# Layer-2 attention: SBUF start offsets of the xl2, et2, base and g2 tiles, and the column split of the aggregation matmuls

A Trainium2 kernel in raw Bass, reviewed for correctness before it was run.

## The reference

~~~python
import numpy as np
import jax
import jax.numpy as jnp
def _softmax(x, axis=-1):
    return jax.nn.softmax(x, axis=axis)
def _gelu(x):
    return jax.nn.gelu(x, approximate=True)
def _silu(x):
    return jax.nn.silu(x)
def _sigmoid(x):
    return jax.nn.sigmoid(x)
def _layernorm(x, axis=-1, eps=1e-05):
    m = jnp.mean(x, axis=axis, keepdims=True)
    v = jnp.var(x, axis=axis, keepdims=True)
    return (x - m) / jnp.sqrt(v + eps)
def _scatter_add(tgt, idx, src, axis=0):
    return tgt.at[idx].add(src)
def _segment_sum(src, seg, n):
    return jax.ops.segment_sum(src, seg, n)
kernel_name = 'mk_gnn_resnorm_d2_gnn_r8_5178b4'
def setup_inputs(seed: int=0):
    np.random.seed(seed)
    _w = jnp.asarray
    def _rec_inputs():
        import jax
        import jax.numpy as jnp
        _gk = jax.random.key(seed)
        x = -0.000364 + 1 * jax.random.normal(jax.random.fold_in(_gk, 1), (1250, 768), jnp.float32)
        _s = jax.random.randint(jax.random.fold_in(_gk, 2), (10000,), 0, 1250, jnp.int32)
        _d = jax.random.randint(jax.random.fold_in(_gk, 3), (10000,), 0, 1250, jnp.int32)
        _loop = jnp.arange(1250, dtype=jnp.int32)
        src = jnp.concatenate([_s, _d, _loop])
        dst = jnp.concatenate([_d, _s, _loop])
        _o = jnp.argsort(dst, stable=True)
        src = src[_o]
        dst = dst[_o]
        return (x, src, dst)
    x, src, dst = _rec_inputs()
    def _L0_gnn_setup():
        import jax, jax.numpy as jnp
        import numpy as np
        N = 2500
        DEG = 16
        E = N * DEG
        H = 12
        DIN = 64
        DOUT = 64
        NEG_SLOPE = 0.2
        key = jax.random.key(seed)
        k_h, k_src, k_w, k_al, k_ar, k_wr = jax.random.split(key, 6)
        std = 1.414 * np.sqrt(2.0 / (DIN + DOUT))
        h = jax.random.normal(k_h, (N, H * DIN), dtype=jnp.float32)
        src = jax.random.randint(k_src, (E,), 0, N, dtype=jnp.int64)
        dst = jnp.repeat(jnp.arange(N, dtype=jnp.int64), DEG)
        W = jax.random.normal(k_w, (DOUT, DIN), dtype=jnp.float32) * std
        attn_l = jax.random.normal(k_al, (1, H, DOUT), dtype=jnp.float32) * std
        attn_r = jax.random.normal(k_ar, (1, H, DOUT), dtype=jnp.float32) * std
        W_res = jax.random.normal(k_wr, (DOUT, DIN), dtype=jnp.float32) * std
        return {'h': h, 'src': src, 'dst': dst, 'W': W, 'attn_l': attn_l, 'attn_r': attn_r, 'W_res': W_res}
    _L0_gnn_all = _L0_gnn_setup()
    _L0_gnn_in = {k: v for k, v in _L0_gnn_all.items() if k in ('W', 'attn_l', 'attn_r', 'W_res')}
    del _L0_gnn_all
    def _L1_gnn_setup():
        import jax, jax.numpy as jnp
        import numpy as np
        N_NODES = 2500
        N_EDGES = 20000
        IN_DIM = 768
        HID = 256
        HEADS = 4
        OUT_DIM = 768
        LN_EPS = 1e-05
        def _add_self_loops(edge_index, n):
            loop = jnp.arange(n, dtype=edge_index.dtype)
            return jnp.concatenate([edge_index, jnp.stack([loop, loop])], axis=1)
        def gat_conv(x, edge_index, W, a_src, a_dst, bias, heads, out_ch, concat):
            n = x.shape[0]
            ei = _add_self_loops(edge_index, n)
            src, dst = (ei[0], ei[1])
            xl = (x @ W).reshape(n, heads, out_ch)
            alpha_src = jnp.einsum('nhc,hc->nh', xl, a_src)
            alpha_dst = jnp.einsum('nhc,hc->nh', xl, a_dst)
            e = jax.nn.leaky_relu(alpha_src[src] + alpha_dst[dst], 0.2)
            m = jax.ops.segment_max(e, dst, num_segments=n)
            e = jnp.exp(e - m[dst])
            s = jax.ops.segment_sum(e, dst, num_segments=n)
            alpha = e / (s[dst] + 1e-16)
            msg = xl[src] * alpha[:, :, None]
            out = jax.ops.segment_sum(msg, dst, num_segments=n)
            out = out.reshape(n, heads * out_ch) if concat else out.mean(axis=1)
            return out + bias
        def layer_norm(x, g, b):
            mu = jnp.mean(x, axis=-1, keepdims=True)
            var = jnp.var(x, axis=-1, keepdims=True)
            return (x - mu) * jax.lax.rsqrt(var + LN_EPS) * g + b
        key = jax.random.key(seed)
        ks = jax.random.split(key, 16)
        s = 0.02
        HC = HID * HEADS
        return {'x': jax.random.normal(ks[0], (N_NODES, IN_DIM), jnp.float32), 'edge_index': jax.random.randint(ks[1], (2, N_EDGES), 0, N_NODES, jnp.int64 if jax.config.jax_enable_x64 else jnp.int32), 'W1': jax.random.normal(ks[2], (IN_DIM, HC), jnp.float32) * s, 'a_src1': jax.random.normal(ks[3], (HEADS, HID), jnp.float32) * s, 'a_dst1': jax.random.normal(ks[4], (HEADS, HID), jnp.float32) * s, 'b1': jnp.zeros((HC,), jnp.float32), 'g1': jnp.ones((HC,), jnp.float32), 'be1': jnp.zeros((HC,), jnp.float32), 'Wr1': jax.random.normal(ks[5], (IN_DIM, HC), jnp.float32) * s, 'br1': jnp.zeros((HC,), jnp.float32), 'W2': jax.random.normal(ks[6], (HC, OUT_DIM), jnp.float32) * s, 'a_src2': jax.random.normal(ks[7], (1, OUT_DIM), jnp.float32) * s, 'a_dst2': jax.random.normal(ks[8], (1, OUT_DIM), jnp.float32) * s, 'b2': jnp.zeros((OUT_DIM,), jnp.float32), 'g2': jnp.ones((OUT_DIM,), jnp.float32), 'be2': jnp.zeros((OUT_DIM,), jnp.float32), 'Wr2': jax.random.normal(ks[9], (HC, OUT_DIM), jnp.float32) * s, 'br2': jnp.zeros((OUT_DIM,), jnp.float32)}
    _L1_gnn_all = _L1_gnn_setup()
    _L1_gnn_in = {k: v for k, v in _L1_gnn_all.items() if k in ('W1', 'a_src1', 'a_dst1', 'b1', 'g1', 'be1', 'Wr1', 'br1', 'W2', 'a_src2', 'a_dst2', 'b2', 'g2', 'be2', 'Wr2', 'br2')}
    del _L1_gnn_all
    return {'x': x, 'src': src, 'dst': dst, 'L0_gnn_W': _L0_gnn_in['W'], 'L0_gnn_attn_l': _L0_gnn_in['attn_l'], 'L0_gnn_attn_r': _L0_gnn_in['attn_r'], 'L0_gnn_W_res': _L0_gnn_in['W_res'], 'L1_gnn_W1': _L1_gnn_in['W1'], 'L1_gnn_a_src1': _L1_gnn_in['a_src1'], 'L1_gnn_a_dst1': _L1_gnn_in['a_dst1'], 'L1_gnn_b1': _L1_gnn_in['b1'], 'L1_gnn_g1': _L1_gnn_in['g1'], 'L1_gnn_be1': _L1_gnn_in['be1'], 'L1_gnn_Wr1': _L1_gnn_in['Wr1'], 'L1_gnn_br1': _L1_gnn_in['br1'], 'L1_gnn_W2': _L1_gnn_in['W2'], 'L1_gnn_a_src2': _L1_gnn_in['a_src2'], 'L1_gnn_a_dst2': _L1_gnn_in['a_dst2'], 'L1_gnn_b2': _L1_gnn_in['b2'], 'L1_gnn_g2': _L1_gnn_in['g2'], 'L1_gnn_be2': _L1_gnn_in['be2'], 'L1_gnn_Wr2': _L1_gnn_in['Wr2'], 'L1_gnn_br2': _L1_gnn_in['br2']}
def reference(x, src, dst, L0_gnn_W, L0_gnn_attn_l, L0_gnn_attn_r, L0_gnn_W_res, L1_gnn_W1, L1_gnn_a_src1, L1_gnn_a_dst1, L1_gnn_b1, L1_gnn_g1, L1_gnn_be1, L1_gnn_Wr1, L1_gnn_br1, L1_gnn_W2, L1_gnn_a_src2, L1_gnn_a_dst2, L1_gnn_b2, L1_gnn_g2, L1_gnn_be2, L1_gnn_Wr2, L1_gnn_br2):
    import jax
    import jax.numpy as jnp
    def _L0_gnn_ref(h, src, dst, W, attn_l, attn_r, W_res):
        import jax, jax.numpy as jnp
        import numpy as np
        N = 2500
        DEG = 16
        E = N * DEG
        H = 12
        DIN = 64
        DOUT = 64
        NEG_SLOPE = 0.2
        n = h.shape[0]
        hv = h.reshape(n, H, DIN)
        ft = jnp.einsum('nhd,od->nho', hv, W)
        a1 = jnp.sum(ft * attn_l, axis=-1)
        a2 = jnp.sum(ft * attn_r, axis=-1)
        e = jax.nn.leaky_relu(a1[src] + a2[dst], negative_slope=NEG_SLOPE)
        m = jax.ops.segment_max(e, dst, num_segments=n)
        m = jnp.where(jnp.isfinite(m), m, 0.0)
        w = jnp.exp(e - m[dst])
        denom = jax.ops.segment_sum(w, dst, num_segments=n)
        alpha = w / jnp.maximum(denom[dst], 1e-16)
        msg = alpha[:, :, None] * ft[src]
        agg = jax.ops.segment_sum(msg, dst, num_segments=n)
        res = jnp.einsum('nhd,od->nho', hv, W_res)
        out = jax.nn.relu((agg + res).reshape(n, H * DOUT))
        return out
    def _L1_gnn_ref(x, edge_index, W1, a_src1, a_dst1, b1, g1, be1, Wr1, br1, W2, a_src2, a_dst2, b2, g2, be2, Wr2, br2):
        import jax, jax.numpy as jnp
        import numpy as np
        N_NODES = 2500
        N_EDGES = 20000
        IN_DIM = 768
        HID = 256
        HEADS = 4
        OUT_DIM = 768
        LN_EPS = 1e-05
        def _add_self_loops(edge_index, n):
            loop = jnp.arange(n, dtype=edge_index.dtype)
            return jnp.concatenate([edge_index, jnp.stack([loop, loop])], axis=1)
        def gat_conv(x, edge_index, W, a_src, a_dst, bias, heads, out_ch, concat):
            n = x.shape[0]
            ei = _add_self_loops(edge_index, n)
            src, dst = (ei[0], ei[1])
            xl = (x @ W).reshape(n, heads, out_ch)
            alpha_src = jnp.einsum('nhc,hc->nh', xl, a_src)
            alpha_dst = jnp.einsum('nhc,hc->nh', xl, a_dst)
            e = jax.nn.leaky_relu(alpha_src[src] + alpha_dst[dst], 0.2)
            m = jax.ops.segment_max(e, dst, num_segments=n)
            e = jnp.exp(e - m[dst])
            s = jax.ops.segment_sum(e, dst, num_segments=n)
            alpha = e / (s[dst] + 1e-16)
            msg = xl[src] * alpha[:, :, None]
            out = jax.ops.segment_sum(msg, dst, num_segments=n)
            out = out.reshape(n, heads * out_ch) if concat else out.mean(axis=1)
            return out + bias
        def layer_norm(x, g, b):
            mu = jnp.mean(x, axis=-1, keepdims=True)
            var = jnp.var(x, axis=-1, keepdims=True)
            return (x - mu) * jax.lax.rsqrt(var + LN_EPS) * g + b
        h0 = x
        h = gat_conv(x, edge_index, W1, a_src1, a_dst1, b1, HEADS, HID, True)
        h = layer_norm(h, g1, be1)
        h = jax.nn.relu(h)
        h = h + (h0 @ Wr1 + br1)
        h1 = h
        h = gat_conv(h, edge_index, W2, a_src2, a_dst2, b2, 1, OUT_DIM, False)
        h = layer_norm(h, g2, be2)
        h = h + (h1 @ Wr2 + br2)
        return h
    edge_index = jnp.stack([src, dst])
    x = _layernorm(x + _L0_gnn_ref(x, src, dst, L0_gnn_W, L0_gnn_attn_l, L0_gnn_attn_r, L0_gnn_W_res), axis=-1)
    x = _layernorm(x + _L1_gnn_ref(x, edge_index, L1_gnn_W1, L1_gnn_a_src1, L1_gnn_a_dst1, L1_gnn_b1, L1_gnn_g1, L1_gnn_be1, L1_gnn_Wr1, L1_gnn_br1, L1_gnn_W2, L1_gnn_a_src2, L1_gnn_a_dst2, L1_gnn_b2, L1_gnn_g2, L1_gnn_be2, L1_gnn_Wr2, L1_gnn_br2), axis=-1)
    return x
_drawn_inputs = setup_inputs
def setup_inputs(seed=0):
    import zlib
    import numpy as np
    out = dict(_drawn_inputs(seed))
    spreads = {'L1_gnn_b1': (0.0, 0.1),
     'L1_gnn_g1': (1.0, 0.2),
     'L1_gnn_be1': (0.0, 0.1),
     'L1_gnn_br1': (0.0, 0.1),
     'L1_gnn_b2': (0.0, 0.1),
     'L1_gnn_g2': (1.0, 0.2),
     'L1_gnn_be2': (0.0, 0.1),
     'L1_gnn_br2': (0.0, 0.1)}
    factors = {}
    for name, (base, spread) in spreads.items():
        noise = np.random.default_rng([zlib.crc32(name.encode()), seed]).standard_normal(out[name].shape)
        drawn = base * np.exp(spread * noise) if base else spread * noise
        out[name] = jnp.asarray(drawn.astype(out[name].dtype))
    for name, factor in factors.items():
        out[name] = (out[name] * factor).astype(out[name].dtype)
    return out
~~~

## The kernel before

This version passed the check below.

Parts that the change does not touch are left out, as marked.

~~~python
from contextlib import ExitStack
import concourse.bass as bass
from concourse import mybir
F32 = mybir.dt.float32
F32R = mybir.dt.float32r
BF16 = mybir.dt.bfloat16
F16 = mybir.dt.float16
I32 = mybir.dt.int32
U16 = mybir.dt.uint16
ALU = mybir.AluOpType
ACT = mybir.ActivationFunctionType
AX = mybir.AxisListType.X
P = 128
BANK = 512
NO_EDGE_FACTOR = 1.0e29
FAR_BELOW = -1.0e38
WHOLE = 2.0 ** 23
MIN_CEILING = 1.0e29
MAX_FLOOR = -1.0e29
SLOPE = 0.2
LN_EPS = 1e-5
LN_TINY = 2.0 ** -60
def gnn_kernel(nc, x, src, dst, W0, attn_l, attn_r, Wres, W1, a_src1, a_dst1, b1, g1, be1, Wr1, br1,
               W2, a_src2, a_dst2, b2, g2, be2, Wr2, br2, out):
    N, D = x.shape
    E = src.shape[0]
# ... lines 27 to 29 left out
    HC = H1 * C1
    NT = (N + P - 1) // P
    KT = D // P
    KH = HC // P
    EP = 125
    ET = E // EP
# ... lines 36 to 38 left out
    last_rows = rows[-1]
    pieces = [(c, min(BANK, N - c)) for c in range(0, N, BANK)]
    NP = len(pieces)
    def tiles_of(piece):
        c, w = pieces[piece]
        return range(c // P, (c + w + P - 1) // P)
    RING = 8
    GT = 5
    GROUPS = ET // GT
    WIN = 48
    KEPT = GROUPS - 1
    HT = NT // 2
    assert GROUPS * GT == ET and GROUPS % 2 == 0 and NT % 2 == 0 and NT * WIN <= BANK
    x1_dram = nc.dram_tensor("x1_spill", (N, D), F32, kind="Internal").ap()
    base_dram = nc.dram_tensor("base_spill", (N, D), F32, kind="Internal").ap()
    rows_dram = nc.dram_tensor("rows_spill", (2, H0, N), F32, kind="Internal").ap()
    res_dram = nc.dram_tensor("res_spill", (N, D), F32, kind="Internal").ap()
    rows1_dram = nc.dram_tensor("rows1_spill", (2, H1, N), F32, kind="Internal").ap()
    rows2_dram = nc.dram_tensor("rows2_spill", (2, N), F32, kind="Internal").ap()
    lc_dram = nc.dram_tensor("lc_spill", (N, N), F32, kind="Internal").ap()
    res1_dram = nc.dram_tensor("res1_spill", (N, HC), F32, kind="Internal").ap()
    with ExitStack() as ctx:
        def sbuf(name, free, dt=F32, parts=P):
            return ctx.enter_context(nc.sbuf_tensor(name, [parts] + list(free), dt))
        def sem(name):
            return ctx.enter_context(nc.semaphore(name))
# ... lines 65 to 69 left out
        diag_ln = sbuf("diag_ln", [NT])
        row_max = sbuf("row_max", [RING])
        recip0 = sbuf("recip0", [2, H0])
        den0 = sbuf("den0", [NT, H0])
# ... lines 74 to 80 left out
        psum = ctx.enter_context(nc.psum_tensor("psum", [P, 8, BANK], F32))
# ... lines 82 to 84 left out
        def region(name, words):
# ... lines 86 to 88 left out
            return regions.enter_context(nc.sbuf_tensor(name, [P, words], F32))
        LC2 = region("LC", NT * N)
        LC = LC2[:, 0:NT * N].rearrange("p (a b) -> p a b", a=NT)
        row_words = region("rowbuf", 2 * N)
        rows_flat = row_words[:, 0:2 * N]
        rowbuf = rows_flat.rearrange("p (a b) -> p a b", a=2)
        colbuf = region("colbuf", 3 * BANK)
        R1 = region("R1", RING * N + NT * 2 * H0)
        R2 = region("R2", NT * HC + 2 * NT)
        ET_LINE = 16
        R3 = region("R3", 2 * NT * D + ET_LINE)
        def overlay(stack, *places):
            made, at = [], 0
            for name, reg, start, shape in places:
                start += region_at[reg]
                assert start % 8 == 0 and start >= at
                if start > at:
                    stack.enter_context(nc.sbuf_tensor(f"{name}_before", [P, start - at], F32))
                words = (shape[0] * shape[1] + 7) // 8 * 8
                t = stack.enter_context(nc.sbuf_tensor(name, [P, words], F32R))
                made.append(t[:, 0:shape[0] * shape[1]].rearrange("p (a b) -> p a b", a=shape[0]))
                at = start + words
            return made
        banks = [psum[:, b, :] for b in range(8)]
# ... lines 113 to 129 left out
        CT = LC
        edge_at = [0]
        def edge_view(shape, dt=F32, parts=P):
            ap = view(R1, edge_at[0], shape, dt, parts)
            n = 1
            for size in shape:
                n *= size
            edge_at[0] += n if dt in (F32, I32) else (n + 1) // 2
            assert edge_at[0] <= RING * N
            return ap
        HOT = 2 * GT
        edge_rows = [(0, P), (P, ET - P)]
        iota_h = edge_view([N], F16)
        PROJ, KG, XW = C0 + 2, KT // 2, 2 * P
        RHS_AT = NT * D + 4 * P
        hot_at = [RHS_AT + KT * PROJ + j * (NT * WIN // 2) for j in range(GT + 1)]
        assert hot_at[GT] <= NT * (D + XW)
        hot_cell = [edge_view([NT * WIN], BF16, EP) for _ in range(GT)]
        hot_cell += [view(R2, at, [NT * WIN], BF16, EP) for at in hot_at[0:GT]]
        PAIR = 2 * GT
        hot_rows = [edge_view([P, PAIR], BF16, EP) for _ in range(2)]
        iota_rows = edge_view([P, PAIR], F16, EP)
        assert PAIR % 2 == 0 and ET % PAIR == 0
        zeros = edge_view([BANK], BF16, EP)
        src_row = edge_view([ET], F16, EP)
        src_cell, dst_rel = (edge_view([ET], F32, EP) for _ in range(2))
# ... lines 156 to 162 left out
        groups_i = edge_view([GT * EP], I32, GROUPS)
        assert iota_at <= 4 * N and edge_at[0] >= 6 * N
        hot_full = [edge_view([N], BF16, EP) for _ in range(2)]
        hot_part = [edge_view([2 * P], BF16, EP) for _ in range(2)]
# ... lines 167 to 169 left out
        group_ends = edge_view([3], F32, GROUPS)
        x_in = view(R2, 0, [NT, D])
        xT = view(R3, 0, [KT, N])
        acc0 = view(R3, NT * D, [NT, D])
        W0_twice = view(R2, NT * D, [2, C0], F32, C0)
        Wres_twice = view(R2, NT * D + P, [2, C0], F32, C0)
        attn_in = view(R2, NT * D + 2 * P, [C0], F32, 2 * H0)
        attnT = view(R2, NT * D + 3 * P, [2 * H0], F32, C0)
        HG = 2 * KG
        rhs = view(R2, RHS_AT, [KT, PROJ])
        assert KG * PROJ <= BANK and 4 * P + KT * PROJ <= NT * XW
        ring = view(R1, 0, [RING, N])
        RING0, SETS0 = 4, 3
        row_bufs0 = [[rowbuf[:, 0, :], rowbuf[:, 1, :]]]
        row_bufs0 += [[ring[:, at, :], ring[:, at + 1, :]] for at in range(RING0, RING, 2)]
        exp_bufs0 = [view(R3, b * NT * XW, [NT, XW]) for b in range(3)] + [view(R2, NT * D, [NT, XW])]
        assert 3 * NT * XW <= NT * D and NT * (D + XW) <= R2.shape[1] and len(row_bufs0) == SETS0
        rowsT = view(rows_flat, 0, [2, N], F32, HG)
        rowsT_late = [view(colbuf, at, [BANK], F32, HG) for at in (0, 2 * BANK)]
        late_rows = {1: NP, 4: NP + 1, 6: NP + 2}
        aggT = view(colbuf, BANK, [2, XW])
        att_part0 = view(R1, RING * N, [NT, 2 * H0])
        turn0 = [psum[:, 3 * b:3 * b + 3, :].rearrange("p a b -> p (a b)")[:, 0:NT * P].rearrange(
            "p (s d) -> p s d", s=NT) for b in range(2)]
# ... lines 194 to 197 left out
        x0 = [view(rows_flat, b * D, [D]) for b in range(X0 - X0_LATE)]
        x0 += [view(R2, (NT - 2) * HC + b * D, [D]) for b in range(X0_LATE)]
        assert (X0 - X0_LATE) * D <= 2 * N and NT * D <= (NT - 2) * HC and X0_LATE * D <= 2 * HC
        BLOCKS1, WBUFS1 = 2 * H1, 3
        w1_words = KT * C1
        HALF_LINE = 8
        w1_at = [(HALF_LINE, HALF_LINE + w1_words), (HALF_LINE + 2 * w1_words, RING0 * N + 2 * w1_words),
                 (RING0 * N, RING0 * N + w1_words)]
        w1_raw = [view(R1, lo, [KT, C1]) for hi, lo in w1_at]
        br1_at = [HALF_LINE + 3 * w1_words, RING0 * N + 3 * w1_words]
        b1_b = view(rows_flat, 2 * N - HC, [HC])
        xl1 = view(R2, 0, [NT, H1, C1])
        h_buf = view(R2, 0, [NT, HC])
        a1_b = [view(colbuf, 0, [2, C1])] + [view(rows_flat, b * 2 * C1, [2, C1]) for b in range(2)]
        assert HC + 4 * C1 <= 2 * N and HC + N <= 2 * N
        br1_b = [view(R1, at, [C1]) for at in br1_at]
        RES1 = 4
        res1 = [view(colbuf, (2 + b) * C1, [C1]) for b in range(RES1)]
        rowsT1 = view(rows_flat, 0, [N], F32, H1)
        assert br1_at[0] + C1 <= RING0 * N and br1_at[1] + C1 <= RING * N and (2 + RES1) * C1 <= colbuf.shape[1]
        RING1 = 4
        junk1 = view(R1, RING * N, [C1], BF16)
        junk_loop = view(R1, RING * N + C1 // 2, [P], BF16)
        ring1 = view(R1, RING1 * N, [RING1, N])
        row_bufs1 = [[rowbuf[:, 0, :], rowbuf[:, 1, :]], [ring[:, 0, :], ring[:, 1, :]]]
        turn1 = turn0
        acc1 = [psum[:, 6 + b, 0:C1] for b in range(2)]
        res1_at = [2 * N + 4 + b * HC for b in range(2)]
        res1_back = [view(R1, at, [HC]) for at in res1_at]
        vecs1 = view(R3, 0, [2, HC])
        assert res1_at[1] + HC <= RING1 * N
        w2_words = 2 * D
        region_of = {"LC": LC2, "rowbuf": row_words, "colbuf": colbuf, "R1": R1, "R2": R2, "R3": R3}
        w2_at = [("R3", 2 * HC), ("R3", 2 * HC + w2_words), ("rowbuf", 0), ("colbuf", 0)]
        w2_at += [("LC", j * w2_words) for j in range(4)]
        wr2_at = [("LC", (4 + j) * w2_words) for j in range(4)]
        wr2_at += [("R1", RING1 * N + j * w2_words) for j in range(3)] + [("R3", 2 * NT * C1)]
        W2_EARLY = 4
        xl2_at = [("R1", j * D) for j in range(3)]
        xl2_at += [("R3", 2 * NT * C1 + w2_words + j * D) for j in range(4)] + [("R3", 4 * NT * C1 + 4 * HC)]
        xl2_at += [("R1", at) for at in res1_at]
        assert len(w2_at) == len(wr2_at) == KH and len(xl2_at) == NT and 8 * w2_words <= NT * N
        assert 2 * HC + 2 * w2_words <= 2 * NT * C1 and w2_words <= colbuf.shape[1]
        w2_raw, wr2_raw = ([view(region_of[name], at + D, [D]) for name, at in places] for places in (w2_at, wr2_at))
        xl2 = [view(region_of[name], at, [D]) for name, at in xl2_at]
        junk2 = view(R3, 2 * NT * C1 + w2_words + 4 * D, [D], BF16)
        a2_b = [view(R3, s * D, [D]) for s in range(2)]
        br2_b, be2_b, b2_b = (view(R3, 2 * N + s * D, [D]) for s in range(3))
        x1_back = [view(colbuf, b * D, [D]) for b in range(2)]
        rowsT2 = view(rows_flat, 0, [2, N], F32, 1)
        ring2 = view(R3, 0, [RING1, N])
        assert 2 * D <= 2 * N and 5 * D <= RING1 * N + D and RING1 * N <= 2 * NT * C1
        y_bufs = [view(R3, 2 * NT * C1 + b * D, [D]) for b in range(2)] + x1_back
        BASE_TILES = 3
        et2_at = [("R3", 2 * NT * C1 + w2_words + 4 * D + p * NT * P) for p in range(2)]
        et2_at += [("R1", RING1 * N + p * NT * P) for p in range(2)]
        base_at = RING1 * N + 2 * NT * P
        base_sb = [view(R1, base_at + b * D, [D]) for b in range(BASE_TILES)]
        g2_b = view(R3, 4 * NT * C1 + 2 * HC, [D])
        assert et2_at[1][1] + NT * P <= 4 * NT * C1 + 2 * HC and base_at + BASE_TILES * D <= RING * N
        turn2 = turn0[0]
        acc2 = [psum[:, 4 + 2 * b:6 + 2 * b, :].rearrange("p a b -> p (a b)")[:, 0:D] for b in range(2)]
        halves = [(0, BANK), (BANK, D - BANK)]
        regions.close()
        with ExitStack() as layer1:
            w1_places = sorted((at, f"w1_{part}_{b}") for b in range(WBUFS1)
                               for at, part in zip(w1_at[b], ("hi", "lo")))
            w1_tiles = overlay(layer1, *[(name, "R1", at, [KT, C1]) for at, name in w1_places],
                               ("x1T_hi", "R3", 0, [NT * KT, P]), ("x1T_lo", "R3", NT * D, [NT * KT, P]))
        w1_made = {name: tile for (at, name), tile in zip(w1_places, w1_tiles)}
        w1_hi, w1_lo = ([w1_made[f"w1_{part}_{b}"] for b in range(WBUFS1)] for part in ("hi", "lo"))
        x1T_hi, x1T_lo = w1_tiles[2 * WBUFS1:]
        with ExitStack() as attention1:
            xl_hi_even, xl_lo_even, xl_hi_odd, xl_lo_odd, et_hi_0, et_lo_0, et_hi_1, et_lo_1 = overlay(
                attention1, *[(f"xl_{name}", "R3", b * NT * C1, [NT, C1]) for b, name in enumerate(
                    ("hi_even", "lo_even", "hi_odd", "lo_odd"))],
                *[(f"et_{name}", "R3", 4 * NT * C1 + ET_LINE + b * NT * P, [NT, P]) for b, name in enumerate(
                    ("hi_0", "lo_0", "hi_1", "lo_1"))])
        xl_hi, xl_lo = [xl_hi_even, xl_hi_odd], [xl_lo_even, xl_lo_odd]
        et_hi, et_lo = [et_hi_0, et_hi_1], [et_lo_0, et_lo_1]
        assert 4 * NT * C1 + 4 * NT * P <= 2 * NT * D and ET_LINE <= R3.shape[1] - 2 * NT * D
        region_order = {name: n for n, name in enumerate(("LC", "rowbuf", "colbuf", "R1", "R2", "R3"))}
        places2 = [(f"w2_{part}_{k}", w2_at[k][0], w2_at[k][1] + p * D, [1, D])
                   for k in range(KH) for p, part in enumerate(("hi", "lo"))]
        places2 += [(f"wr2_{part}_{k}", wr2_at[k][0], wr2_at[k][1] + p * D, [1, D])
                    for k in range(KH) for p, part in enumerate(("hi", "lo"))]
        places2 += [(f"xl2_lo_{i}", name, at, [1, D]) for i, (name, at) in enumerate(xl2_at)]
        places2 += [(f"h1T_{part}_{b}", "R3", 4 * NT * C1 + (2 * b + p) * HC, [KH, P])
                    for b in range(2) for p, part in enumerate(("hi", "lo"))]
        places2.sort(key=lambda place: (region_order[place[1]], place[2]))
        with ExitStack() as products2:
            made2 = {place[0]: tile for place, tile in zip(places2, overlay(products2, *places2))}
        w2_hi, w2_lo = ([made2[f"w2_{part}_{k}"][:, 0, :] for k in range(KH)] for part in ("hi", "lo"))
        wr2_hi, wr2_lo = ([made2[f"wr2_{part}_{k}"][:, 0, :] for k in range(KH)] for part in ("hi", "lo"))
        xl2_lo = [made2[f"xl2_lo_{i}"][:, 0, :] for i in range(NT)]
        h1T_hi, h1T_lo = ([made2[f"h1T_{part}_{b}"] for b in range(2)] for part in ("hi", "lo"))
        tiles2 = overlay(
            ctx, *[(f"et2_{part}_1", *et2_at[2 + p], [NT, P]) for p, part in enumerate(("hi", "lo"))],
            *[(f"xl2_hi_{i}", "R2", i * HC, [1, D]) for i in range(NT)],
            *[(f"et2_{part}_0", *et2_at[p], [NT, P]) for p, part in enumerate(("hi", "lo"))])
        et2_hi, et2_lo = ([tiles2[NT + 2 + p], tiles2[p]] for p in range(2))
        xl2_hi = [tile[:, 0, :] for tile in tiles2[2:NT + 2]]
        class S:
            pass
        S.edges_in, S.w_in, S.x_in = (sem(n) for n in ("edges_in", "w_in", "x_in"))
        S.x0_in = [sem(f"x0_in_{b}") for b in range(X0)]
        S.w1_in = [sem(f"w1_in_{b}") for b in range(WBUFS1)]
        S.a1_in = [sem("a1_in_0"), sem("a1_in_1")]
        S.br1_in = [sem(f"br1_in_{b}") for b in range(2)]
        S.vecs1_in = sem("vecs1_in")
        S.x1_out = [sem(f"x1_out_{b}") for b in range(3)]
        S.res1_out = [sem(f"res1_out_{b}") for b in range(RES1)]
        S.res1_in = [sem(f"res1_in_{b}") for b in range(2)]
        S.w2_in = [sem("w2_in_early"), sem("w2_in_even"), sem("w2_in_odd")]
        S.wr2_in, S.vecs2_in, S.bias2_in, S.row2_in = (sem(n) for n in ("wr2_in", "vecs2_in", "bias2_in", "row2_in"))
        S.lc_out, S.lc_in = sem("lc_out"), [sem(f"lc_in_{b}") for b in range(3)]
        S.x1_back = [sem(f"x1_back_{b}") for b in range(2)]
        S.base_out = [sem(f"base_out_{b}") for b in range(2)]
        S.base_in = [sem(f"base_in_{b}") for b in range(BASE_TILES)]
        S.y_out = [sem(f"y_out_{b}") for b in range(4)]
        S.const, S.prep, S.edges_turned = (sem(n) for n in ("const", "prep", "edges_turned"))
        CONST_IOTA, CONST_EARLY, CONST_LOOPS = 2, 11, 13
        S.cleared, S.groups_in = sem("cleared"), sem("groups_in")
        S.win_hot, S.win_free, S.win_added = (sem(n) for n in (
            "win_hot_ready", "win_hot_free", "win_sum_added"))
        S.win_kept = sem("win_rest_kept")
        S.all_hot, S.all_free, S.all_sum, S.all_kept, S.counted = (sem(n) for n in (
            "all_hot_ready", "all_hot_free", "all_sum_ready", "all_sum_kept", "edges_counted"))
        S.w_turned, S.attnT, S.rhs_w, S.wa, S.rhs, S.x_turned, S.xT, S.ft_sum, S.ft = (sem(n) for n in (
            "w_turned", "attnT", "rhs_w", "wa", "rhs", "x_turned", "xT", "ft_sum", "ft"))
        S.diag, S.counts_turned, S.lc_ln, S.lc = (sem(n) for n in (
            "diag", "counts_turned", "lc_ln", "lc"))
        S.rows_turned, S.rowsT, S.rows_out, S.res_out, S.terms0 = (sem(n) for n in (
            "rows_turned", "rowsT", "rows_out", "res_out", "terms0"))
        S.row_in = [sem(f"row_in_{b}") for b in range(SETS0)]
# ... lines 333 to 338 left out
        DIAG_EXP, DIAG_SHIFTED, DIAG_WHOLE, DIAG_LN = NT + 1, NT + 2, NT + 3, NT + 4
# ... lines 340 to 357 left out
        U = NT // 2
# ... lines 359 to 376 left out
        TURNS = 2 * NT - 1
        def recips1(r):
            h, i = divmod(r, NT)
            return 12 * h + 2 * min(i // 2, HT - 1) + (2 if i == NT - 1 else 0)
        def side_bank(use):
            return banks[3] if use % 2 else banks[7]
# ... lines 383 to 392 left out
        order1 += [(b, i) for i in range(NT) for b in (BLOCKS1 - 2, BLOCKS1 - 1)]
        at1 = {step: p for p, step in enumerate(order1)}
        XLS1 = H1 * NT
        assert len(at1) == BLOCKS1 * NT and all(b < H1 for b, i in order1[:XLS1])
        turn_after1 = {(1, i): i + 1 for i in range(NT - 3)}
        turn_after1[(2, NT - 3)] = NT - 2
# ... lines 399 to 403 left out
        LOOPS_EXP, LOOPS_LN = 31, 50
        dots_after1 = {p: 1 + p % 2 for p in range(XLS1, XLS1 + 11)}
        assert DOTS1_EARLY + sum(dots_after1.values()) >= XLS1
        def block_done1(b):
            return at1[(b, NT - 1)] + 1
# ... lines 409 to 424 left out
        def slot1(r):
            return ring1[:, r % RING1, :]
        step_tile2 = list(range(NT)) + [NT - 2, NT - 1] + list(range(NT - 2))
        step_turn2 = list(range(NT)) + [NT - 2, NT - 1] + list(range(NT, 2 * NT - 2))
        TURNS2 = 2 * NT - 2
        assert all(v % 2 == u % 2 for v, u in enumerate(step_turn2))
        def turned_ahead2(v):
            return v < 2 * NT and step_turn2[v] not in step_turn2[:v]
        def cols_of(tiles):
            at, places = 0, []
            for i in tiles:
                places.append((at, rows[i]))
                at += rows[i]
            return places
        def window_psum(half):
            return banks[4 * half][:, 0:NT * WIN].rearrange("p (i w) -> p i w", w=WIN)
        all_sum = [[banks[0], banks[1], banks[2]], [banks[4], banks[5], banks[6]]]
        PREP_EDGES_F, PREP_MAX, PREP_CLIP, PREP_ENDS = 4, 6, 7, 8
        PREP_SRC, PREP_PARTS, PREP_BASE_I, PREP_BEHIND, PREP_WIDEST, PREP_BASE, PREP_REL, PREP_CELL = 9, 11, 13, 14, 15, 17, 18, 19
        def sync_program(e):
# ... lines 445 to 470 left out
            def load_w1(b):
                weights, at = (W1, b) if b < H1 else (Wr1, b - H1)
                if b >= WBUFS1:
                    e.wait_ge(S.gemm1, block_done1(b - WBUFS1))
                e.dma_start(w1_raw[b % WBUFS1], weights[:, at * C1:(at + 1) * C1].rearrange(
                    "(k p) c -> p k c", p=P)).then_inc(S.w1_in[b % WBUFS1], 16)
            def load_a1(h):
# ... lines 478 to 640 left out
            load_lc(range(4, 6), 1)
            e.dma_start(g2_b, spread(g2)).then_inc(S.vecs2_in, 16)
            for b in range(2):
                e.wait_ge(S.base_out[b], 16 * U)
# ... lines 645 to 696 left out
        SEGMENTS = [range(0, 3), range(3, GT)]
        COUNTS = len(SEGMENTS) * GROUPS
        W_COUNTS, FIRST_COUNTS, TURN_COUNTS = 2, 8, 26
# ... lines 700 to 705 left out
        def pe_program(e):
# ... lines 707 to 847 left out
            def turn_agg0(n):
# ... lines 849 to 852 left out
                if n >= 1:
                    e.wait_ge(S.agg_kept, n)
                for j, (at, m) in enumerate(cols_of(unit_tiles0(n))):
                    last = e.matmul(banks[7][0:m, j * P:(j + 1) * P], aggT[:, b, at:at + m], w0_diag[:, :],
                                    start=True, stop=True)
                last.then_inc(S.agg_turned, 1)
# ... lines 859 to 878 left out
            def gemm1(p):
# ... lines 880 to 892 left out
                else:
                    steps = [(k, part) for k in range(KT) for part in (parts[0], parts[2], parts[1])]
                for n, (k, (xs, ws)) in enumerate(steps):
                    if n == (2 * KT if w_late else KT if x_late else 0):
                        e.wait_ge(S.w1_lo, split_order1.index(b) + 1)
                    if n == (2 * KT if x_late else 0):
                        e.wait_ge(S.x1T_lo, i + 1)
                    last = e.matmul(gemm_bank1(p)[0:m, 0:C1], xs[:, i * KT + k, 0:m], ws[b % WBUFS1][:, k, :],
                                    start=(n == 0), stop=(n == len(steps) - 1))
                last.then_inc(S.gemm1, 1)
# ... lines 903 to 919 left out
            use0(UNITS0 - 1, range(HT, NT))
            for p, step in enumerate(order1):
                gemm1(p)
                if p == 0:
                    turn_agg0(UNITS0 - 1)
                if step in turn_after1:
                    turn_x1(turn_after1[step])
                if step == (H1 + 1, 7):
                    e.wait_ge(S.dots1, 2 * XLS1)
                    for piece, (c, w) in enumerate(pieces):
# ... lines 930 to 933 left out
                        last.then_inc(S.rows_turned, 1)
                if step == (BLOCKS1 - 1, NT - 2):
                    turn_exp1(0)
            def use1(r):
# ... lines 938 to 944 left out
                for s in range(NT):
                    m = rows[s]
                    for step, (cols, xs) in enumerate(((et_hi, xl_hi), (et_hi, xl_lo), (et_lo, xl_hi))):
                        last = e.matmul(acc1[r % 2][0:w, :], cols[r % 2][0:m, s, 0:w], xs[h % 2][0:m, s, :],
                                        start=(s == 0 and step == 0), stop=(s == NT - 1 and step == 2))
                last.then_inc(S.used1, 1)
            def turn_h1(u):
# ... lines 952 to 963 left out
            def gemm2(v, ks):
# ... lines 965 to 974 left out
                for k in ks:
# ... lines 976 to 979 left out
                    if v == NT:
                        e.wait_ge(S.wr2_lo, k + 1)
                    for step, (hs, ws) in enumerate(((h1T_hi, his), (h1T_hi, los), (h1T_lo, his))):
                        for c, w in halves:
                            last = e.matmul(acc2[v % 2][0:m, c:c + w], hs[v % 2][:, k, 0:m], ws[k][:, c:c + w],
                                            start=(k == 0 and step == 0), stop=(k == KH - 1 and step == 2))
                if ks[-1] == KH - 1:
                    last.then_inc(S.gemm2, 1)
            def turn_exp2(r):
                n_dst = rows[r]
                e.wait_ge(S.exp2, r + 1)
                if r:
                    e.wait_ge(S.et2_lo, r)
                for s in range(NT):
                    m = rows[s]
                    last = e.transpose(turn2[0:m, s, 0:n_dst], ring2[0:n_dst, r % RING1, s * P:s * P + m],
                                       ident[0:n_dst, 0:n_dst])
                last.then_inc(S.turned2, 1)
            def use2(r):
                n_dst = rows[r]
                e.wait_ge(S.et2_lo, r + 1)
                if r == 0:
                    e.wait_ge(S.xl2_lo, NT)
                if r < 2:
                    e.wait_ge(S.base, NT - 1 + r)
                else:
                    e.wait_ge(S.y_conv, r - 1)
                if r == NT - 1:
                    for c, w in halves:
                        for s in range(NT):
                            m = rows[s]
                            for step, (cols, xs) in enumerate(((et2_hi, xl2_hi), (et2_hi, xl2_lo), (et2_lo, xl2_hi))):
                                last = e.matmul(acc2[r % 2][0:n_dst, c:c + w], cols[r % 2][0:m, s, 0:n_dst],
                                                xs[s][0:m, c:c + w], start=(s == 0 and step == 0),
                                                stop=(s == NT - 1 and step == 2))
                        last.then_inc(S.used2, 1)
                    return
                for s in range(NT):
                    m = rows[s]
                    for step, (cols, xs) in enumerate(((et2_hi, xl2_hi), (et2_hi, xl2_lo), (et2_lo, xl2_hi))):
                        for c, w in halves:
                            last = e.matmul(acc2[r % 2][0:n_dst, c:c + w], cols[r % 2][0:m, s, 0:n_dst],
                                            xs[s][0:m, c:c + w], start=(s == 0 and step == 0),
                                            stop=(s == NT - 1 and step == 2))
                last.then_inc(S.used2, 1)
            def turn_row2(piece):
                c, w = pieces[piece]
                for i in tiles_of(piece):
                    m = rows[i]
                    last = e.transpose(banks[piece][0:1, i * P - c:i * P - c + m], att[0:m, i, 0:1], ident[0:m, 0:m])
                last.then_inc(S.rows_turned, 1)
            for r in range(ROWS1):
                if r + 1 < ROWS1:
                    turn_exp1(r + 1)
                else:
                    turn_h1(0)
                use1(r)
            turn_amid2 = list(range(NT - 1)) + [NT + 5, NT + 6]
            for v in range(2 * NT):
                if v in turn_amid2:
                    gemm2(v, range(KH // 2))
                    turn_h1(step_turn2[v + 1])
                    gemm2(v, range(KH // 2, KH))
                else:
                    if turned_ahead2(v + 1):
                        turn_h1(step_turn2[v + 1])
                    if v + 1 == 2 * NT:
                        e.wait_ge(S.h1T_lo, TURNS2)
                        turn_exp2(0)
                    gemm2(v, range(KH))
                if v == NT + 4:
                    e.wait_ge(S.dots2, 2 * NT)
                    turn_row2(0)
                    turn_row2(1)
                if v == NT + 5:
                    turn_row2(2)
            for r in range(NT):
                if r + 1 < NT:
                    turn_exp2(r + 1)
                use2(r)
        def act_program(e):
# ... lines 1061 to 1077 left out
            def keep_until(kept, counts):
                for g in range(kept, min(counts // len(SEGMENTS), KEPT)):
                    keep_window(g)
                return max(kept, min(counts // len(SEGMENTS), KEPT))
            kept = keep_until(0, W_COUNTS)
            bank = side_bank(0)
# ... lines 1084 to 1128 left out
            for s in range(NT):
                k = NT - 1 - s
                m = rows[k]
                e.wait_ge(S.counts_turned, min(2 * s + 2, TURNS))
                e.activation(LC[0:m, k, 0:k * P + m], turn_sum(s, 0)[0:m, 0:k * P + m], ACT.Ln, bias=tiny[0:m, :],
                             scale=2.0).then_inc(S.lc_ln, 1)
# ... lines 1135 to 1137 left out
            def exp0(r):
# ... lines 1139 to 1142 left out
                e.activation(ring[0:m, r % RING0, :], ring[0:m, r % RING0, :], ACT.Exp,
                             bias=row_max[0:m, r % RING:r % RING + 1], scale=-1.0,
                             accum_out=den0[0:m, i, h:h + 1]).then_inc(S.exp0, 1)
            def split_w1(b):
# ... lines 1147 to 1207 left out
            def exp1(r):
                h, i = divmod(r, NT)
                m = rows[i]
                e.wait_ge(S.least1, r + 1)
                e.activation(slot1(r)[0:m, :], slot1(r)[0:m, :], ACT.Exp, bias=row_max[0:m, r % RING:r % RING + 1],
                             scale=-1.0, accum_out=den0[0:m, i, h:h + 1]).then_inc(S.exp1, 1)
            def keep_exp1(r):
# ... lines 1215 to 1251 left out
            def split_xl2(i):
                m = rows[i]
                e.wait_ge(S.h1_turned, NT + min(i + 1, NT - 2))
                e.wait_ge(S.xl2_b2, i + 1)
                e.copy(xl2_hi[i][0:m, :], xl2[i][0:m, :]).then_inc(S.xl2_hi, 1)
# ... lines 1257 to 1371 left out
        def windows_dve(e, rows_of_pair):
# ... lines 1373 to 1377 left out
            def add(g, base):
# ... lines 1379 to 1382 left out
                window_ = CT[:, :, bass.ds(base, width)]
                e.wait_ge(S.win_kept, min(g + 1, KEPT))
                if g:
                    e.wait_ge(S.win_added, g)
# ... lines 1387 to 1426 left out
        def dve_program(e):
# ... lines 1428 to 1435 left out
            e.wait_ge(S.groups_in, 16)
            e.tensor_reduce(group_ends[:, 0:1], groups_i, AX, ALU.min).then_inc(S.prep, 1)
            e.tensor_reduce(group_ends[:, 1:2], groups_i, AX, ALU.max).then_inc(S.prep, 1)
            e.wait_ge(S.prep, PREP_MAX)
            e.tensor_scalar(group_ends[:, 0:1], group_ends[:, 0:1], float(N - WIN), None, ALU.min).then_inc(S.prep, 1)
            e.wait_ge(S.prep, PREP_CLIP)
            e.tensor_tensor(group_ends[:, 2:3], group_ends[:, 1:2], group_ends[:, 0:1],
# ... lines 1443 to 1476 left out
            def mask(k):
                m = rows[k]
                e.wait_ge(S.lc_ln, 2 * (NT - 1 - k) + 1)
                e.scalar_tensor_tensor(out=LC[0:m, k, :], in0=LC[0:m, k, :], scalar=NO_EDGE_FACTOR, in1=LC[0:m, k, :],
                                       op0=ALU.mult, op1=ALU.min).then_inc(S.lc, 1)
            e.wait_ge(S.counted, 1)
            def leaky0(r):
# ... lines 1484 to 1494 left out
            def least0(r):
# ... lines 1496 to 1502 left out
                if r >= RING:
                    e.wait_ge(S.exp0, r - RING + 1)
                e.tensor_tensor_reduce(slot, slot, LC[0:m, i, :], -1.0, MIN_CEILING, ALU.add, ALU.min,
                                       row_max[0:m, r % RING:r % RING + 1]).then_inc(S.least0, 1)
            def norm_stats(v, i, parts):
                m = rows[i]
# ... lines 1509 to 1621 left out
            def leaky1(r):
# ... lines 1623 to 1631 left out
                if r >= RING1:
                    e.wait_ge(S.turned1, r - RING1 + 1)
                e.scalar_tensor_tensor(out=slot1(r)[0:m, :], in0=row_slope[0:m, :],
                                       scalar=att[0:m, i, 2 * H1 + h:2 * H1 + h + 1], in1=row[0:m, :], op0=ALU.add,
                                       op1=ALU.max).then_inc(S.leaky1, 1)
            def least1(r):
# ... lines 1638 to 1640 left out
                if r >= RING:
                    e.wait_ge(S.exp1, r - RING + 1)
                e.tensor_tensor_reduce(slot1(r)[0:m, :], slot1(r)[0:m, :], LC[0:m, i, :], -1.0, MIN_CEILING, ALU.add,
                                       ALU.min, row_max[0:m, r % RING:r % RING + 1]).then_inc(S.least1, 1)
            def recip1(r, count):
                h, i = divmod(r, NT)
# ... lines 1647 to 1797 left out
            def leaky2(r):
# ... lines 1799 to 1805 left out
                if r >= RING1:
                    e.wait_ge(S.turned2, r - RING1 + 1)
                e.scalar_tensor_tensor(out=ring2[0:m, r % RING1, :], in0=rowbuf[0:m, 0, :], scalar=att[0:m, r, 2:3],
                                       in1=rowbuf[0:m, 1, :], op0=ALU.add, op1=ALU.max).then_inc(S.leaky2, 1)
            def least2(r):
# ... lines 1811 to 1816 left out
                if r >= RING:
                    e.wait_ge(S.exp2, r - RING + 1)
                e.tensor_tensor_reduce(slot, slot, LC[0:m, r, :], -1.0, MIN_CEILING, ALU.add, ALU.min,
                                       row_max[0:m, r % RING:r % RING + 1]).then_inc(S.least2, 1)
            def recip2(r):
                m = rows[r]
# ... lines 1823 to 1834 left out
            def last_norms(r):
# ... lines 1836 to 1845 left out
                e.wait_ge(S.rstd, v + 1)
                e.wait_ge(S.base_in[r % BASE_TILES], 16 * (r // BASE_TILES + 1))
                e.scalar_tensor_tensor(out=y, in0=y, scalar=rstd[0:m, r:r + 1], in1=base_sb[r % BASE_TILES][0:m, :],
                                       op0=ALU.mult, op1=ALU.add).then_inc(S.y_based, 1)
# ... lines 1850 to 1926 left out
        def pool_program(e):
# ... lines 1928 to 1973 left out
            for k in range(KH - 1):
                e.wait_ge(S.w2_hi, k + 1)
                e.wait_ge(S.leaky1, min(NT * (H1 - 1) + 7 + k, ROWS1))
                if k == W2_EARLY:
                    e.wait_ge(S.least1, ROWS1)
# ... lines 1979 to 2015 left out
_INS = ['x', 'src', 'dst', 'L0_gnn_W', 'L0_gnn_attn_l', 'L0_gnn_attn_r', 'L0_gnn_W_res', 'L1_gnn_W1',
# ... lines 2017 to 2019 left out
def kernel(**inputs):
# ... lines 2021 to 2026 left out
    for name in _INS:
        a = _np.ascontiguousarray(inputs[name])
        arrays[f"in_{name}_dram"] = a
        args.append(nc.dram_tensor(f"in_{name}_dram", a.shape, _mybir.dt.from_np(a.dtype), kind="ExternalInput").ap())
    out = nc.dram_tensor("out_dram", inputs['x'].shape, _mybir.dt.float32, kind="ExternalOutput").ap()
# ... lines 2032 to 2035 left out
~~~

## The change

The change moves the layer-2 operands to new starts inside their SBUF regions: `xl2` 0..2 and `xl2_hi` by 24 words, the two `xl2` tiles in the residual buffers by 80, and the two `et2` sets by 16 and 32. `base_sb` and `g2_b` move along behind the `et2` sets. It also issues the aggregation products of `use2` as three equal 256-column matmuls instead of 512 plus 256. One start flag and one stop flag are kept per PSUM bank, and the arithmetic is meant to stay the same while the tensor engine's stream runs more evenly.

~~~diff
--- before.py
+++ after.py
@@ -232,11 +232,13 @@
         w2_at += [("LC", j * w2_words) for j in range(4)]
         wr2_at = [("LC", (4 + j) * w2_words) for j in range(4)]
         wr2_at += [("R1", RING1 * N + j * w2_words) for j in range(3)] + [("R3", 2 * NT * C1)]
         W2_EARLY = 4
-        xl2_at = [("R1", j * D) for j in range(3)]
+        XL_LINE, RES_LINE, ET0_LINE, ET1_LINE = 24, 80, 16, 32
+        xl2_at = [("R1", XL_LINE + j * D) for j in range(3)]
         xl2_at += [("R3", 2 * NT * C1 + w2_words + j * D) for j in range(4)] + [("R3", 4 * NT * C1 + 4 * HC)]
-        xl2_at += [("R1", at) for at in res1_at]
+        xl2_at += [("R1", at + RES_LINE) for at in res1_at]
+        assert XL_LINE + 3 * D <= min(res1_at) and RES_LINE + D <= HC
         assert len(w2_at) == len(wr2_at) == KH and len(xl2_at) == NT and 8 * w2_words <= NT * N
         assert 2 * HC + 2 * w2_words <= 2 * NT * C1 and w2_words <= colbuf.shape[1]
         w2_raw, wr2_raw = ([view(region_of[name], at + D, [D]) for name, at in places] for places in (w2_at, wr2_at))
         xl2 = [view(region_of[name], at, [D]) for name, at in xl2_at]
@@ -248,17 +250,19 @@
         ring2 = view(R3, 0, [RING1, N])
         assert 2 * D <= 2 * N and 5 * D <= RING1 * N + D and RING1 * N <= 2 * NT * C1
         y_bufs = [view(R3, 2 * NT * C1 + b * D, [D]) for b in range(2)] + x1_back
         BASE_TILES = 3
-        et2_at = [("R3", 2 * NT * C1 + w2_words + 4 * D + p * NT * P) for p in range(2)]
-        et2_at += [("R1", RING1 * N + p * NT * P) for p in range(2)]
-        base_at = RING1 * N + 2 * NT * P
+        et2_at = [("R3", 2 * NT * C1 + w2_words + 4 * D + ET0_LINE + p * NT * P) for p in range(2)]
+        et2_at += [("R1", RING1 * N + ET1_LINE + p * NT * P) for p in range(2)]
+        base_at = RING1 * N + ET1_LINE + 2 * NT * P
         base_sb = [view(R1, base_at + b * D, [D]) for b in range(BASE_TILES)]
-        g2_b = view(R3, 4 * NT * C1 + 2 * HC, [D])
-        assert et2_at[1][1] + NT * P <= 4 * NT * C1 + 2 * HC and base_at + BASE_TILES * D <= RING * N
+        g2_b = view(R3, 4 * NT * C1 + 2 * HC + ET0_LINE, [D])
+        assert et2_at[1][1] + NT * P <= 4 * NT * C1 + 2 * HC + ET0_LINE and base_at + BASE_TILES * D <= RING * N
         turn2 = turn0[0]
         acc2 = [psum[:, 4 + 2 * b:6 + 2 * b, :].rearrange("p a b -> p (a b)")[:, 0:D] for b in range(2)]
         halves = [(0, BANK), (BANK, D - BANK)]
+        thirds = [(c, D // 3) for c in range(0, D, D // 3)]
+        assert BANK % (D // 3) == 0
         regions.close()
         with ExitStack() as layer1:
             w1_places = sorted((at, f"w1_{part}_{b}") for b in range(WBUFS1)
                                for at, part in zip(w1_at[b], ("hi", "lo")))
@@ -292,9 +296,9 @@
         xl2_lo = [made2[f"xl2_lo_{i}"][:, 0, :] for i in range(NT)]
         h1T_hi, h1T_lo = ([made2[f"h1T_{part}_{b}"] for b in range(2)] for part in ("hi", "lo"))
         tiles2 = overlay(
             ctx, *[(f"et2_{part}_1", *et2_at[2 + p], [NT, P]) for p, part in enumerate(("hi", "lo"))],
-            *[(f"xl2_hi_{i}", "R2", i * HC, [1, D]) for i in range(NT)],
+            *[(f"xl2_hi_{i}", "R2", XL_LINE + i * HC, [1, D]) for i in range(NT)],
             *[(f"et2_{part}_0", *et2_at[p], [NT, P]) for p, part in enumerate(("hi", "lo"))])
         et2_hi, et2_lo = ([tiles2[NT + 2 + p], tiles2[p]] for p in range(2))
         xl2_hi = [tile[:, 0, :] for tile in tiles2[2:NT + 2]]
         class S:
@@ -1016,12 +1020,12 @@
                     return
                 for s in range(NT):
                     m = rows[s]
                     for step, (cols, xs) in enumerate(((et2_hi, xl2_hi), (et2_hi, xl2_lo), (et2_lo, xl2_hi))):
-                        for c, w in halves:
+                        for c, w in thirds:
                             last = e.matmul(acc2[r % 2][0:n_dst, c:c + w], cols[r % 2][0:m, s, 0:n_dst],
-                                            xs[s][0:m, c:c + w], start=(s == 0 and step == 0),
-                                            stop=(s == NT - 1 and step == 2))
+                                            xs[s][0:m, c:c + w], start=(s == 0 and step == 0 and c % BANK == 0),
+                                            stop=(s == NT - 1 and step == 2 and c != 0))
                 last.then_inc(S.used2, 1)
             def turn_row2(piece):
                 c, w = pieces[piece]
                 for i in tiles_of(piece):
~~~

## The check

The check is the build for the chip, then a run in the instruction-level simulator with its race detector on. The run must end, and the outputs must be finite and agree with the reference within bounds. The ways it can end:

A. it passes
B. a data race: two accesses to the same memory (SBUF, PSUM or DRAM) that nothing orders, a PSUM bank conflict among them
C. a semaphore race: a wait that different increments can meet, or an increment or clear that is not ordered with a wait and can change what the wait sees
D. deadlock or hang: instructions wait on each other for ever, whether the build finds the cycle, the simulator stops, or the run times out
E. NaN or inf turns up in an output or on the way
F. wrong values: finite, but they differ from the reference by more than the check allows
G. a read of memory that was never written or still holds another tile's data, or an access out of bounds
H. the build refuses the kernel: no space, an operand or instruction that the hardware rules do not allow, or a check of the builder such as low-precision accumulation
I. the chip stops the program with an error

## The review, before the run

Sizes: N=1250, D=768, NT=10, HC=1024, C1=256, KH=8, P=128. The last tile has 98 rows.

**PSUM, `use2`.** `thirds` is (0,256), (256,256), (512,256).
- The c=0 matmul starts bank 0 of the pair, and that clears the written-bits of the whole 2 KiB bank on the quadrants it writes. This is the zero-region rule of the Trainium skill's PSUM page.
- The first c=256 matmul has no start. It finds clear bits and overwrites, then accumulates. c=512 starts the second bank.
- Partitions `0:n_dst` are the same for all three. The stop falls on c=256 and c=512, the last matmul of each bank. A group checker that works by column rather than by bank is a small risk.
- The branch `r == NT - 1` keeps `halves` and is unchanged.

**R1.**
- `xl2` 0..2 now cover 24..2328, still inside the row-buffer pair 0..2500.
- The residual pair moves to 2584..3352 and 3608..4376, inside `res1_back` (2504..3528, 3528..4552). Tiles 8 and 9 depend on the h rows that consumed those buffers.
- `et2_*_1` covers 5032..7592 and `base_sb` 7592..9896, below 10000. `et2_*_1` is filled only after `turn_exp2(1)`, which PE issues after the last `gemm2`. The base loads follow `e.wait_ge(S.base_out[b], 16 * U)`.

**R2.** `xl2_hi_i` covers 24+1024i..792+1024i, inside h tile i. `split_xl2` waits on `S.h1_turned` for that tile's last transpose. The last tile ends at 10008 of 10260.

**Overlay.** Every new start adds a multiple of 8, and the order within each region is kept. The new asserts hold: 2328 ≤ 2504 and 848 ≤ 1024. The `et2` bound is 12304 ≤ 12304.

**R3, the place that deserves the least trust.**
- `et2_hi_0` now covers 9744..11024 and `et2_lo_0` covers 11024..12304.
- `h1T_b` lies at `4 * NT * C1 + (2 * b + p) * HC`, so `h1T_hi_1` covers 12288..13312.
- Before the change `et2_lo_0` ended at exactly 12288 and met only set 0 of `h1T`. It now covers the first 16 words of `h1T_hi_1`, which are k=0, columns 0..15.
- The old assert stopped at `4 * NT * C1 + 2 * HC`, which is that boundary. The new one adds `ET0_LINE` and protects only the moved `g2_b`.

The order of uses decides whether this overlap matters.
- At v=19 PE runs `e.wait_ge(S.h1T_lo, TURNS2)`, then `turn_exp2(0)`, then `gemm2(v, range(KH))`.
- `S.turned2` reaching 1 therefore proves that `gemm2(18)` has finished reading `h1T[0]`. It says nothing about `gemm2(19)`, which reads `hs[v % 2]`, that is `h1T_hi[1]`, in the k=0 matmuls.
- The split of exp tile 0 fills `et2_lo[0]` for s=9, columns 112..127, on 98 partitions. Those are words 12288..12304. `use2(0)` reads that slice with `n_dst` = 128, so it must be written.
- Placing `turn_exp2(0)` ahead of the last product evidently lets the split overlap it. `use2(0)` asks only for `S.base` ≥ 9, not 10.
- In the visible code no wait on `S.gemm2` = 20 stands between that transpose and the split.

The splitting engine's code is left out. If it handles the base of v=19 first, the accesses are ordered. That would leave PE idle and defeat the early transpose.

By timing the k=0 matmuls probably read before the low part is written, so values may come out right. A detector that follows ordering still reports the unordered read and write.

**`g2_b`.** It covers 12304..13072, inside `h1T_hi_1` as before. Its DMA follows `load_lc(range(4, 6), 1)`, whose target overlaps `wr2` 0, so it should already come after the last product.

**Semaphores and numerics.** No count, wait or increment changes. `last` is still the final matmul of the c=512 third. Products and sums are the same.

Chances: A 0.20, B 0.70, C 0.01, D 0.01, E 0.01, F 0.03, G 0.02, H 0.02, I 0.00.
Forecast: B.

## The result

The version failed with a data race.

~~~text
RaceCondition: Single-core race (core 0)
WRITE(et2_lo_0) without proper synchronization with prior op READ(h1T_hi_1) which is PE instruction #6532, but this WRITE is only synchronized with PE instructions through #6528.
Prior Instruction I-8831 :  PE Matmult out=[dt.float32@psum_set+3584:[[4096, 128], [1, 256]]] in=[dt.float32r@wr2_lo_0_set+512:[[768, 128], [1, 256]], dt.float32r@h1T_hi_1_set:[[1024, 128], [1, 128]]] start_tensor_calc=False stop_tensor_calc=False tile_size=(128, 128) tile_position=(0, 0) 
Current Instruction I-15321 : DVE TensorTensor wait:S[et2_hi]>=1 out=[dt.float32r@et2_lo_0_set:[[1280, 128], [1, 1280]]] in=[dt.float32@psum_set:[[4096, 128], [1, 1280]], dt.float32@et2_hi_0_set:[[1280, 128], [1, 1280]]] op=AluOpType.subtract  update:S[et2_lo]++1
Prior Instruction Traceback:
  File 
~~~

## The repair

A later version passed the same check. Against the failing version:

~~~diff
--- before.py
+++ after.py
@@ -229,19 +229,19 @@
         w2_words = 2 * D
         region_of = {"LC": LC2, "rowbuf": row_words, "colbuf": colbuf, "R1": R1, "R2": R2, "R3": R3}
         w2_at = [("R3", 2 * HC), ("R3", 2 * HC + w2_words), ("rowbuf", 0), ("colbuf", 0)]
         w2_at += [("LC", j * w2_words) for j in range(4)]
         wr2_at = [("LC", (4 + j) * w2_words) for j in range(4)]
         wr2_at += [("R1", RING1 * N + j * w2_words) for j in range(3)] + [("R3", 2 * NT * C1)]
         W2_EARLY = 4
         XL_LINE, RES_LINE, ET0_LINE, ET1_LINE = 24, 80, 16, 32
         xl2_at = [("R1", XL_LINE + j * D) for j in range(3)]
-        xl2_at += [("R3", 2 * NT * C1 + w2_words + j * D) for j in range(4)] + [("R3", 4 * NT * C1 + 4 * HC)]
+        xl2_at += [("R3", 2 * NT * C1 + w2_words + j * D) for j in range(4)] + [("R3", 4 * NT * C1 + 4 * HC + P)]
         xl2_at += [("R1", at + RES_LINE) for at in res1_at]
         assert XL_LINE + 3 * D <= min(res1_at) and RES_LINE + D <= HC
         assert len(w2_at) == len(wr2_at) == KH and len(xl2_at) == NT and 8 * w2_words <= NT * N
         assert 2 * HC + 2 * w2_words <= 2 * NT * C1 and w2_words <= colbuf.shape[1]
         w2_raw, wr2_raw = ([view(region_of[name], at + D, [D]) for name, at in places] for places in (w2_at, wr2_at))
         xl2 = [view(region_of[name], at, [D]) for name, at in xl2_at]
         junk2 = view(R3, 2 * NT * C1 + w2_words + 4 * D, [D], BF16)
         a2_b = [view(R3, s * D, [D]) for s in range(2)]
         br2_b, be2_b, b2_b = (view(R3, 2 * N + s * D, [D]) for s in range(3))
@@ -280,19 +280,19 @@
         xl_hi, xl_lo = [xl_hi_even, xl_hi_odd], [xl_lo_even, xl_lo_odd]
         et_hi, et_lo = [et_hi_0, et_hi_1], [et_lo_0, et_lo_1]
         assert 4 * NT * C1 + 4 * NT * P <= 2 * NT * D and ET_LINE <= R3.shape[1] - 2 * NT * D
         region_order = {name: n for n, name in enumerate(("LC", "rowbuf", "colbuf", "R1", "R2", "R3"))}
         places2 = [(f"w2_{part}_{k}", w2_at[k][0], w2_at[k][1] + p * D, [1, D])
                    for k in range(KH) for p, part in enumerate(("hi", "lo"))]
         places2 += [(f"wr2_{part}_{k}", wr2_at[k][0], wr2_at[k][1] + p * D, [1, D])
                     for k in range(KH) for p, part in enumerate(("hi", "lo"))]
         places2 += [(f"xl2_lo_{i}", name, at, [1, D]) for i, (name, at) in enumerate(xl2_at)]
-        places2 += [(f"h1T_{part}_{b}", "R3", 4 * NT * C1 + (2 * b + p) * HC, [KH, P])
+        places2 += [(f"h1T_{part}_{b}", "R3", 4 * NT * C1 + b * ET0_LINE + (2 * b + p) * HC, [KH, P])
                     for b in range(2) for p, part in enumerate(("hi", "lo"))]
         places2.sort(key=lambda place: (region_order[place[1]], place[2]))
         with ExitStack() as products2:
             made2 = {place[0]: tile for place, tile in zip(places2, overlay(products2, *places2))}
         w2_hi, w2_lo = ([made2[f"w2_{part}_{k}"][:, 0, :] for k in range(KH)] for part in ("hi", "lo"))
         wr2_hi, wr2_lo = ([made2[f"wr2_{part}_{k}"][:, 0, :] for k in range(KH)] for part in ("hi", "lo"))
         xl2_lo = [made2[f"xl2_lo_{i}"][:, 0, :] for i in range(NT)]
         h1T_hi, h1T_lo = ([made2[f"h1T_{part}_{b}"] for b in range(2)] for part in ("hi", "lo"))
         tiles2 = overlay(
~~~

## Which parts matter

Each of these was run through the same check:

- only the part of the repair at lines 238 to 238 (from `xl2_at += [("R3", 2 * NT * C1 + w2_words + j * D) for j in range(4)] +`) of the failing version: failed with a data race, as before
- only the part of the repair at lines 289 to 289 (from `places2 += [(f"h1T_{part}_{b}", "R3", 4 * NT * C1 + (2 * b + p) * HC, `) of the failing version: was refused by the build ("AssertionError:  /   line 2036, in kernel: gnn_kernel(nc, *args, out) /   line 293, in gnn_kernel: made2 = {place[0]: tile for place, tile in zip(places2, overlay(products2, *places2))}")

## Why

**The fault.** `ET0_LINE` = 16 is added to `et2_at` for set 0, while the `h1T` set-1 tiles stay where they were.

With NT = 10, C1 = 256, HC = 1024, D = 768 and `w2_words` = 1536, the words in R3 are:
- `et2_hi_0`: 5120 + 1536 + 3072 + 16 = 9744..11024.
- `et2_lo_0`: 11024..12304. Before the change it ended at 12288.
- `h1T_hi_1`: `4 * NT * C1 + 2 * HC` = 12288..13312.

Sixteen words are now shared. They are s=9, columns 112..127 of `et2_lo_0`, and k=0, columns 0..15 of `h1T_hi_1`. The old assert bounded the end of `et2_lo_0` by exactly 12288. The change added `ET0_LINE` to that bound, so the build no longer objects.

**The order of events.** On PE, trip v=19 runs `turn_exp2(0)` and then `gemm2(v, range(KH))`. The last transpose increments `S.turned2`. The write in the message carries `wait:S[et2_hi]>=1`, so it belongs to the split of exp tile 0. That split can start from the transposes without waiting for `gemm2(19)`.

The numbers fit this. Within k=0, `h1T_hi` is read by step 0 (two halves) and step 1 (two halves), which makes four matmuls. The reported read is the fourth: `wr2_lo_0_set+512` with 256 columns, and k=0 of `h1T_hi_1`. It is #6532, and the write is ordered only through #6528, four earlier. If each matmul and transpose takes one number and waits take none, #6528 is the last transpose of `turn_exp2(0)`. Its 128 stationary columns agree with `step_tile2[19]` = 7, a full tile.

The rest of `et2_lo_0`, and `et2_hi_0` from word 10240 on, overlies `h1T` set 0. PE last reads set 0 in `gemm2(18)`, before those transposes, so that overlap is ordered.

**The repair.** The cure is `b * ET0_LINE` in the `h1T` places. `h1T_hi_1` moves to 12304..13328 and `h1T_lo_1` to 13328..14352. `et2_lo_0` now ends where `h1T_hi_1` begins, so the shared words are gone. This removes the conflict itself and does not merely quiet the detector.

The `+ P` on the `xl2` entry only makes room. Without it, tile 7 starts at 14336, below the new end 14352, and `start >= at` in `overlay` fails. The run of line 289 alone shows this: an AssertionError at the `overlay` call of line 293. Line 238 alone moves that tile to 14464..15232 and leaves the sixteen words shared, so the race stayed. Both lines are needed.

`XL_LINE`, `RES_LINE`, `ET1_LINE`, the moved `g2_b` and the `thirds` flags stand unchanged in the version that passed. They have nothing to do with the fault.

**Not settled.**
- Why the shift is 128 words. By the assert, 16 would do (not run).
- Whether a wait for the last `gemm2` before the split, or `ET0_LINE` = 0, would also pass (not run).
- Whether any value was actually damaged in the failing run.

## On a chip

It could do harm: TensorE and VectorE run independently unless a semaphore orders them, as the Trainium skill's "Trainium Architecture" page says, so the split could overwrite sixteen columns of the `h1T_hi_1` operand before the last product reads them, giving wrong values in the first sixteen rows of tile 7. By the code the reads come in the first four matmuls after the transposes, while by the message the write must also wait for `et2_hi`, so the right order is likely but not guaranteed; no chip run is shown.

## The review in hindsight

The forecast was right and so was the place. Two steps decided it. The first was arithmetic: `et2_lo_0` "now covers the first 16 words of `h1T_hi_1`", with the loosened assert read as the sign of a crossed boundary. The second was order: `S.turned2` reaching 1 proves `gemm2(18)` finished and "says nothing about `gemm2(19)`". The tool names exactly that pair of tiles. The review left open whether the splitting engine waits for the base of v=19 first; the run shows that it does not.

One detail was wrong. The review had the split write s=9 "on 98 partitions", taking the row count of the transposed output as that of the split. The tool shows one DVE subtract over 128 partitions and all 1280 words. The conclusion does not depend on it, since the sixteen words are written either way.

The doubt about a group checker working by column was not borne out: the `thirds` flags stand in the version that passed.

## What to carry to other kernels

When a buffer in a hand-laid region is moved by a few words, recompute the end of every moved tile against each tile laid over the same region in another phase; an end that used to equal a neighbour's start is the first place to look. An assert loosened by the same constant as the move is a warning, because the old bound may have protected a second tile. For each new overlap, ask which instruction the writer's semaphore proves finished: a signal from work issued ahead of the last reader does not cover that reader. Moving a tile to cure this can push into the next one, as the half repair here did.
